# A change to a kernel

A Trainium2 kernel in Tile. Each change is traced through the code before it is run; then its result is given, and at the end why.

## The inputs

From the reference program:

~~~python
kernel_name = 'mk_prb_d1_jaxref_r8_3e673c'
~~~

The reference program's inputs, by name, type and shape:

~~~text
L0_attn_x: float32 [8, 512, 128]
L0_attn_ln_g: float32 [128]
L0_attn_ln_b: float32 [128]
L0_attn_combine_w: float32 [128, 256]
L0_attn_combine_b: float32 [128]
L0_attn_f_in_w: float32 [512, 128]
L0_attn_f_conv_w: float32 [256, 4]
L0_attn_f_conv_b: float32 [256]
L0_attn_f_x_w: float32 [40, 256]
L0_attn_f_dt_w: float32 [256, 8]
L0_attn_f_dt_b: float32 [256]
L0_attn_f_A_log: float32 [256, 16]
L0_attn_f_D: float32 [256]
L0_attn_f_out_w: float32 [128, 256]
L0_attn_b_in_w: float32 [512, 128]
L0_attn_b_conv_w: float32 [256, 4]
L0_attn_b_conv_b: float32 [256]
L0_attn_b_x_w: float32 [40, 256]
L0_attn_b_dt_w: float32 [256, 8]
L0_attn_b_dt_b: float32 [256]
L0_attn_b_A_log: float32 [256, 16]
L0_attn_b_D: float32 [256]
L0_attn_b_out_w: float32 [128, 256]
L0_ffn_router_w: float32 [8, 128]
L0_ffn_gate_w: float32 [8, 352, 128]
L0_ffn_up_w: float32 [8, 352, 128]
L0_ffn_down_w: float32 [8, 128, 352]
~~~

## The kernel

This version passes the check below.

~~~python
from collections import defaultdict
from contextlib import ExitStack
from types import SimpleNamespace
import concourse.bass as bass
import concourse.tile as tile
from concourse import mybir
from concourse._compat import with_exitstack
from concourse.masks import make_identity
F32 = mybir.dt.float32
BF16 = mybir.dt.bfloat16
I32 = mybir.dt.int32
AF = mybir.ActivationFunctionType
ALU = mybir.AluOpType
AX = mybir.AxisListType
P = 128
EPS = 1e-5
DIRS = ("f", "b")
L, D, DI, R, NS, KC, E = 512, 128, 256, 8, 16, 4, 8
NH, NJ = DI // P, L // P
BY_ACT = (1, 3, 5, 7, 9, 11, 13, 15)
FIRST_BY_ACT = (3, 5, 7, 11, 13, 15)
LAST_BY_ACT, LAST_C = BY_ACT + (4, 6, 10, 12, 14), (11, 13, 15)
ROWS, ROW_C, ROW_DT = 3 * NS, 64, 96
NX = ROW_DT + R
def columns():
    at, n = {}, 0
    fields = [("ln_g", 1), ("ln_b", 1), ("rout", E)]
    for d in DIRS:
        fields += [
            ((d, k), w) for k, w in (
                ("in", 2 * DI), ("conv_w", NH * KC), ("conv_b", NH), ("A_log", NH * NS),
                ("D", NH), ("x", NH * NX),
            )
        ]
    for d in DIRS:
        fields.append(((d, "out"), DI))
    fields += [("comb", 2 * D), ("dt", 2 * DI), ("comb_b", D)]
    for k, w in fields:
        at[k] = slice(n, n + w)
        n += w
    return at, n
@with_exitstack
def block_kernel(ctx: ExitStack, tc: tile.TileContext, a: dict, out: bass.AP):
    nc = tc.nc
    x = a["x"]
    NB = x.shape[0]
    NT = NB * NJ
    NC = a["expert_w"].shape[2] // (3 * P)
    NK = NT + E - 1
    PS = bass.MemoryType.PSUM
    def pool(name, bufs, **k):
        return ctx.enter_context(tc.tile_pool(name=name, bufs=bufs, **k))
    const, big, tmp = pool("const", 1), pool("big", 1), pool("tmp", 1)
    two, stp, rep, ffn = pool("two", 2), pool("stp", 4), pool("rep", 6), pool("ffn", 4)
    ps_y, ps_b = pool("ps_y", 1, space=PS), pool("ps_b", 4, space=PS)
    ps_mm = pool("ps_mm", 2, space=PS)
    dram = pool("dram", 1, space=bass.MemoryType.DRAM)
    def mm(shape, name):
        return ps_mm.tile(shape, F32, tag="mm", name=name)
    def term(shape, name):
        return ps_b.tile(shape, F32, tag="b", name=name)
    xt = big.tile([P, NT, D], F32, name="xt")
    at, width = columns()
    pk = const.tile([P, width], F32, name="pk")
    cuts = [0, at["f", "conv_w"].start, at["b", "in"].start, at["f", "out"].start, width]
    for b in range(NB):
        nc.sync.dma_start(
            xt[:, b * NJ : (b + 1) * NJ, :], x[b].rearrange("(j p) h -> p j h", p=P)
        )
    for lo, hi in zip(cuts, cuts[1:]):
        nc.scalar.dma_start(pk[:, lo:hi], a["pack"][:, lo:hi])
    def halves(k, n):
        return pk[:, at[k]].rearrange("p (h n) -> p h n", n=n)
    rout = pk[:, at["rout"]]
    comb = halves("comb", D)
    comb_b = pk[0:1, at["comb_b"]]
    w = {}
    for i, d in enumerate(DIRS):
        w[d, "in"] = pk[:, at[d, "in"]]
        w[d, "out"] = pk[:, at[d, "out"]]
        w[d, "dt"] = halves("dt", DI)[ROW_DT : NX + 1, i, :]
        for k, n in (("conv_w", KC), ("conv_b", 1), ("A_log", NS), ("D", 1), ("x", NX)):
            w[d, k] = halves((d, k), n)
    eps = const.tile([P, 1], F32, name="eps")
    nc.gpsimd.memset(eps, EPS)
    ident = const.tile([P, P], F32, name="ident")
    make_identity(nc, ident)
    exch = const.tile([P, P], F32, name="exch")
    nc.gpsimd.memset(exch, 0.0)
    nc.gpsimd.affine_select(
        out=exch, in_=exch, compare_op=ALU.not_equal, fill=1.0,
        base=-(P - 1), pattern=[[1, P]], channel_multiplier=1,
    )
    cdt = const.tile([P, L], F32, name="cdt")
    nc.gpsimd.memset(cdt[ROW_DT:], 1.0)
    before = const.tile([P, P], F32, name="before")
    nc.gpsimd.memset(before, 1.0)
    nc.gpsimd.affine_select(
        out=before, in_=before, compare_op=ALU.is_gt, fill=0.0,
        base=0, pattern=[[1, P]], channel_multiplier=-1,
    )
    ones = const.tile([P, P], F32, name="ones")
    nc.gpsimd.memset(ones, 1.0)
    ramp = const.tile([P, NK + 1], F32, name="ramp")
    nc.gpsimd.iota(
        ramp, pattern=[[1, NK + 1]], base=0, channel_multiplier=0,
        allow_small_or_imprecise_dtypes=True,
    )
    steps = const.tile([P, NT], F32, name="steps")
    nc.gpsimd.tensor_scalar_mul(steps, ramp[:, :NT], float(P))
    begins = const.tile([P, E], F32, name="begins")
    nc.gpsimd.memset(begins, 0.0)
    desc = const.tile([P, E], F32, name="desc")
    nc.gpsimd.iota(
        desc, pattern=[[-1, E]], base=E, channel_multiplier=0,
        allow_small_or_imprecise_dtypes=True,
    )
    sel = const.tile([ROWS, NS, P], BF16, name="sel")
    empty = const.tile([P, D + 1], F32, name="empty")
    nc.gpsimd.memset(empty, 0.0)
    nc.gpsimd.iota(
        empty[:, D:], pattern=[[0, 1]], base=NT * P, channel_multiplier=1,
        allow_small_or_imprecise_dtypes=True,
    )
    def weights(d):
        A = const.tile([P, NH, NS], F32, name=f"{d}_A")
        nc.scalar.activation(A, w[d, "A_log"], AF.Exp)
        nc.scalar.mul(A, A, -1.0)
        w[d, "A"] = A
        dd = const.tile([P, NH, P], F32, name=f"{d}_dd")
        for h in range(NH):
            nc.gpsimd.tensor_scalar_mul(dd[:, h, :], ident, w[d, "D"][:, h, :])
        w[d, "dd"] = dd
    def selector():
        nothing = const.tile([P, 1], F32, name="nothing")
        nc.vector.memset(nothing, 0.0)
        for k in range(3):
            nc.gpsimd.affine_select(
                out=sel,
                in_=sel if k else nothing[:ROWS].unsqueeze(2).to_broadcast([ROWS, NS, P]), compare_op=ALU.not_equal, fill=1.0,
                base=-k * NS, pattern=[[-1, NS], [0, P]], channel_multiplier=1,
            )
    def project_weights(d, di):
        mo = const.tile([P, NH, D], F32, name=f"{d}_mo")
        p = mm([P, NH, D], f"pm_{d}")
        for h in range(NH):
            nc.tensor.matmul(
                p[:, h, :], w[d, "out"][:, h * P : (h + 1) * P], comb[:, di, :],
                start=True, stop=True,
            )
        w[d, "mo"] = mo
        return lambda: nc.scalar.copy(mo, p)
    mv = const.tile([P, NT, 2], F32, name="mv")
    rs = const.tile([P, NT], F32, name="rs")
    rs2 = const.tile([P, NT], F32, name="rs2")
    var = const.tile([P, NT], F32, name="var")
    nw = const.tile([P, NT], F32, name="nw")
    xn = {}
    more = const.tile([P, NT], F32, name="more")
    less = const.tile([P, NT], F32, name="less")
    both = const.tile([P, NT], F32, name="both")
    off = const.tile([P, NT], F32, name="off")
    def stats(t):
        st = two.tile([P, 6], F32, tag="st", name=f"st_{t}", bufs=4)
        nc.vector.bn_stats(st, xt[:, t, :])
        nc.vector.bn_aggr(mv[:, t, :], st)
    def inverse_root(dst, src, bias):
        nc.scalar.activation(dst, src, AF.Ln, bias=bias)
        nc.scalar.activation(dst, dst, AF.Exp, scale=-0.5)
    def newton(eng, dst, src, tmp_):
        eng.tensor_mul(tmp_, dst, dst)
        eng.tensor_mul(tmp_, tmp_, src)
        eng.tensor_scalar(tmp_, tmp_, -0.5, 1.5, ALU.mult, ALU.add)
        eng.tensor_mul(dst, dst, tmp_)
    def roots(lo, hi):
        k = slice(lo, hi)
        eng = nc.gpsimd if lo else nc.vector
        eng.tensor_scalar_add(var[:, k], mv[:, k, 1], EPS)
        yield
        inverse_root(rs[:, k], mv[:, k, 1], eps)
        yield
        newton(eng, rs[:, k], var[:, k], nw[:, k])
        eng.tensor_mul(less[:, k], mv[:, k, 0], rs[:, k])
        eng.tensor_scalar_mul(less[:, k], less[:, k], -1.0)
        eng.tensor_scalar_add(more[:, k], rs[:, k], 1.0)
        eng.tensor_mul(var[:, k], rs[:, k], rs[:, k])
        eng.tensor_mul(var[:, k], var[:, k], mv[:, k, 1])
        eng.tensor_scalar_add(var[:, k], var[:, k], EPS)
        yield
        inverse_root(rs2[:, k], var[:, k], 0.0)
        yield
        newton(eng, rs2[:, k], var[:, k], nw[:, k])
        eng.tensor_mul(both[:, k], rs[:, k], rs2[:, k])
        eng.tensor_mul(off[:, k], less[:, k], rs2[:, k])
    def first_norm(t):
        if t % 8 == 0:
            xn[t // 8] = ffn.tile([P, 8, D + 1], F32, tag="we", name=f"xn_{t}", bufs=5)
            nc.gpsimd.iota(
                xn[t // 8][:, :, D], pattern=[[P, 8]], base=t * P, channel_multiplier=1,
                allow_small_or_imprecise_dtypes=True,
            )
        dst = xn[t // 8][:, t % 8, :D]
        if t >= NJ and t % 2:
            nc.gpsimd.tensor_scalar(
                dst, xt[:, t, :], rs[:, t : t + 1], less[:, t : t + 1], ALU.mult, ALU.add
            )
        else:
            nc.scalar.activation(
                dst, xt[:, t, :], AF.Identity, bias=less[:, t : t + 1], scale=rs[:, t : t + 1]
            )
    GROUP = 4
    M = {}
    def logits(b):
        if b == 0:
            room = ffn.tile([P, GROUP * NC * P], F32, tag="g", name="room", bufs=1)
            for i, k in enumerate(("pl", "hot", "num", "rank")):
                M[k] = room[:, i * NT * E : (i + 1) * NT * E]
            M["past"] = room[:, 4 * NT * E :]
            for k in ("pl", "hot", "rank"):
                M[k] = M[k].rearrange("p (t e) -> p t e", e=E)
        p = M["pt", b] = mm([P, L], f"pt_{b}")
        for j in range(NJ):
            nc.tensor.transpose(
                p[:, j * P : (j + 1) * P], xn[b // 2][:, b % 2 * NJ + j, :D], ident
            )
    def turned(b):
        M["xnT", b] = two.tile([P, L], F32, name=f"xnT_{b}", tag="xnT", bufs=1)
        nc.scalar.copy(M["xnT", b], M["pt", b])
    def logits_mm(b):
        p = M["pl", b] = mm([P, NJ, E], f"pl_{b}")
        for j in range(NJ):
            nc.tensor.matmul(
                p[:, j, :], M["xnT", b][:, j * P : (j + 1) * P], rout, start=True, stop=True
            )
    def logits_end(b):
        nc.scalar.copy(M["pl"][:, b * NJ : (b + 1) * NJ, :], M["pl", b])
    def arrange():
        pl = M["pl"]
        def largest(src):
            mx = mm([P, NT], "mx")
            nc.vector.tensor_reduce(mx, src, AX.X, ALU.max)
            return mx.unsqueeze(2).to_broadcast([P, NT, E])
        hot = M["hot"]
        nc.vector.tensor_tensor(hot, pl, largest(pl), ALU.is_equal)
        yield
        nc.gpsimd.tensor_mul(hot, hot, desc.unsqueeze(1).to_broadcast([P, NT, E]))
        yield
        nc.vector.tensor_tensor(hot, hot, largest(hot), ALU.is_equal)
        yield
        flat = hot.rearrange("p t e -> p (t e)")
        p = mm([P, 2, NT, E], "p_rank")
        for i, m in enumerate((before, ones)):
            nc.tensor.matmul(
                p[:, i].rearrange("p t e -> p (t e)"), m, flat, start=True, stop=True
            )
        yield
        num, rank = M["num"].rearrange("p (e t) -> p e t", e=E), M["rank"]
        nc.scalar.copy(num, p[:, 1].rearrange("p t e -> p e t"))
        nc.scalar.copy(rank, p[:, 0])
        yield
        run = M["pl"].rearrange("p t e -> p (t e)").rearrange("p (e t) -> p e t", e=E)
        for e in range(E):
            nc.vector.tensor_tensor_scan(
                run[:, e, :], ones[:, :NT], p[:, 1, :, e], 0.0, ALU.mult, ALU.add
            )
        yield
        small = mm([P, 3, E], "small")
        count, tiles, ends = (small[:, i] for i in range(3))
        nc.vector.tensor_copy(count, run[:, :, NT - 1])
        over = M["past"][:, : E * NT].rearrange("p (e t) -> p e t", e=E)
        nc.vector.tensor_tensor(
            over, count.unsqueeze(2).to_broadcast([P, E, NT]),
            steps.unsqueeze(1).to_broadcast([P, E, NT]), ALU.is_gt,
        )
        nc.vector.tensor_reduce(tiles, over, AX.X, ALU.add)
        nc.vector.tensor_tensor_scan(ends, ones[:, :E], tiles, 0.0, ALU.mult, ALU.add)
        n = E - 1
        nc.vector.tensor_scalar_mul(begins[:, 1:], ends[:, :n], float(P))
        past = M["past"][:, : (NK + 1) * n].rearrange("p (k e) -> p k e", e=n)
        nc.vector.tensor_tensor(
            past, ramp.unsqueeze(2).to_broadcast([P, NK + 1, n]),
            ends[:, :n].unsqueeze(1).to_broadcast([P, NK + 1, n]), ALU.is_ge,
        )
        whose = const.tile([P, NK + 1], F32, name="whose")
        nc.vector.tensor_reduce(whose, past, AX.X, ALU.add)
        M["whose"] = const.tile([P, NK + 1], I32, name="whose_i")
        yield
        nc.gpsimd.tensor_copy(M["whose"], whose)
        nc.gpsimd.tensor_sub(run, run, num)
        nc.gpsimd.tensor_add(run, run, begins.unsqueeze(2).to_broadcast([P, E, NT]))
        nc.gpsimd.tensor_add(rank, rank, run.rearrange("p e t -> p t e"))
        nc.gpsimd.tensor_mul(rank, rank, hot)
        yield
        mx = const.tile([P, NT], F32, name="mx")
        nc.vector.tensor_reduce(mx, rank, AX.X, ALU.add)
        yield
        M["row"] = const.tile([P, NT], I32, name="row_i")
        nc.gpsimd.tensor_copy(M["row"], mx)
    sorted_in = dram.tile([NK * P, D + 1], F32, name="sorted_in")
    by_token = dram.tile([(NT + 1) * P, D], F32, name="by_token")
    def clear(k):
        n = min(GROUP, NK - k)
        nc.sync.dma_start(
            sorted_in[k * P : (k + n) * P, :].rearrange("(k p) h -> p k h", p=P),
            empty.unsqueeze(1).to_broadcast([P, n, D + 1]),
        )
    def scatter(t):
        i = nc.gpsimd.indirect_dma_start(
            sorted_in[:, :], bass.IndirectOffsetOnAxis(ap=M["row"][:, t : t + 1], axis=0),
            xn[t // 8][:, t % 8, :], None,
        )
        tc.add_to_no_dep_group("scatter", i.ins)
    T, G = {}, {}
    def expert_load(k):
        e = nc.sync.value_load(M["whose"][0:1, k : k + 1], min_val=0, max_val=E - 1)
        T[k] = ffn.tile([P, 3, NC, P], F32, tag="we", name=f"we_{k}", bufs=5)
        nc.sync.dma_start(
            T[k].rearrange("p g c i -> p (g c i)"),
            a["expert_w"][bass.ds(e, 1), :, :].rearrange("o p k -> p (o k)"),
        )
    def rows_of(ks, t):
        return t[ks[0] * P : (ks[-1] + 1) * P, :].rearrange("(k p) h -> p k h", p=P)
    def tokens_load(ks):
        t = G[ks[0], "x"] = ffn.tile(
            [P, GROUP, D + 1], F32, tag="xe", name=f"xe_{ks[0]}", bufs=1
        )
        nc.sync.dma_start(t[:, : len(ks), :], rows_of(ks, sorted_in))
    def expert_in(ks):
        p = G[ks[0], "p"] = mm([P, GROUP, P], f"pxe_{ks[0]}")
        for i in range(len(ks)):
            nc.tensor.transpose(p[:, i, :], G[ks[0], "x"][:, i, :D], ident)
    def expert_in_end(ks):
        t = ffn.tile([P, GROUP, P], F32, tag="xeT", name=f"xeT_{ks[0]}", bufs=1)
        nc.scalar.copy(t[:, : len(ks)], G[ks[0], "p"][:, : len(ks)])
        G[ks[0], "xT"] = t
        G[ks[0], "to"] = two.tile([P, GROUP], I32, tag="to", name=f"to_{ks[0]}")
        nc.gpsimd.tensor_copy(G[ks[0], "to"][:, : len(ks)], G[ks[0], "x"][:, : len(ks), D])
    def pieces(ks, b):
        return range(4 * b, min(4 * b + 4, len(ks) * NC))
    def expert_mm(ks, b, which):
        p = G[ks[0], which, b] = mm([P, 4, P], f"pg_{ks[0]}{which}{b}")
        for q in pieces(ks, b):
            i, c = divmod(q, NC)
            nc.tensor.matmul(
                p[:, q - 4 * b, :], T[ks[i]][:, which, c, :], G[ks[0], "xT"][:, i, :],
                start=True, stop=True,
            )
    def part_of_g(ks, b):
        q = pieces(ks, b)
        g = G[ks[0], "g"].rearrange("p k c i -> p (k c) i")
        return g[:, q[0] : q[-1] + 1], len(q)
    def expert_gate_end(ks, b):
        if b == 0:
            G[ks[0], "g"] = ffn.tile(
                [P, GROUP, NC, P], F32, tag="g", name=f"g_{ks[0]}", bufs=1
            )
        g, n = part_of_g(ks, b)
        nc.scalar.copy(g, G[ks[0], 0, b][:, :n])
    def expert_silu(ks):
        g = G[ks[0], "g"][:, : len(ks)]
        nc.scalar.activation(g, g, AF.Silu)
    def expert_up_end(ks, b):
        g, n = part_of_g(ks, b)
        nc.vector.tensor_mul(g, g, G[ks[0], 1, b][:, :n])
    def expert_down(ks, part):
        if part == 0:
            G[ks[0], "p"] = mm([P, GROUP, D], f"pde_{ks[0]}")
        p = G[ks[0], "p"]
        for i, k in list(enumerate(ks))[2 * part : 2 * part + 2]:
            for c in range(NC):
                nc.tensor.matmul(
                    p[:, i, :], G[ks[0], "g"][:, i, c, :], T[k][:, 2, c, :],
                    start=(c == 0), stop=(c == NC - 1),
                )
    def expert_down_end(ks):
        ye = ffn.tile([P, GROUP, D], F32, tag="ye", name=f"ye_{ks[0]}", bufs=1)
        nc.scalar.copy(ye[:, : len(ks)], G[ks[0], "p"][:, : len(ks)])
        G[ks[0], "y"] = ye
    def send(ks, i):
        d = nc.gpsimd.indirect_dma_start(
            by_token[:, :],
            bass.IndirectOffsetOnAxis(ap=G[ks[0], "to"][:, i : i + 1], axis=0),
            G[ks[0], "y"][:, i, :], None,
        )
        tc.add_to_no_dep_group("send", d.ins)
    def fetch(b):
        t = G["out", b] = ffn.tile(
            [P, NJ, D], F32, tag=("xe", "xeT", "ye")[b % 3], name=f"moe_{b}", bufs=1
        )
        nc.sync.dma_start(
            t, by_token[b * L : (b + 1) * L, :].rearrange("(j p) h -> p j h", p=P)
        )
    def fetch_end(b):
        xs = xt[:, b * NJ : (b + 1) * NJ, :]
        nc.gpsimd.tensor_add(xs, xs, G["out", b])
    units = [(b, d) for b in range(NB) for d in DIRS]
    S = {}
    C = [{} for _ in units]
    def prepare(v):
        b, d = units[v]
        eng = nc.gpsimd if v else nc.vector
        here = v in (1, 3, 4, 5)
        ends_log = v in (4, 5)
        bank = mm if v else term
        c = C[v]
        cw, cb = w[d, "conv_w"], w[d, "conv_b"]
        def norm():
            S[b] = tmp.tile([P, NJ, D], F32, tag="xm", name=f"xm_{b}")
            for j in range(NJ):
                t = b * NJ + j
                nc.scalar.activation(
                    S[b][:, j, :], xt[:, t, :], AF.Identity,
                    bias=off[:, t : t + 1], scale=both[:, t : t + 1],
                )
        def residual():
            for t in range(b * NJ, (b + 1) * NJ):
                nc.gpsimd.tensor_scalar(
                    xt[:, t, :], xt[:, t, :], more[:, t : t + 1], less[:, t : t + 1],
                    ALU.mult, ALU.add,
                )
        def turn():
            p = c["p"] = bank([P, L], f"ptm_{v}")
            for j in range(NJ):
                dst = p[:, j * P : (j + 1) * P]
                if d == "f":
                    nc.tensor.transpose(dst, S[b][:, j, :], ident)
                else:
                    nc.tensor.matmul(dst, S[b][:, NJ - 1 - j, :], exch, start=True, stop=True)
        def turn_end():
            c["xin"] = tmp.tile([P, L], F32, name=f"xin_{v}", tag="xin")
            nc.scalar.activation(
                c["xin"], c["p"], AF.Identity, bias=pk[:, at["ln_b"]], scale=pk[:, at["ln_g"]]
            )
        def inner(h):
            p = c["pi", h] = bank([P, L], f"pi_{v}{h}")
            nc.tensor.matmul(
                p, w[d, "in"][:, h * P : (h + 1) * P], c["xin"], start=True, stop=True
            )
        def inner_end(h):
            if h == 0:
                c["acc"] = tmp.tile([P, NH, L], F32, tag="q", name=f"acc_{v}")
            nc.scalar.activation(
                c["acc"][:, h, :], c["pi", h], AF.Identity,
                bias=cb[:, h, :], scale=cw[:, h, KC - 1 : KC],
            )
        def conv(hs=range(NH)):
            for k in range(1, KC):
                for h in hs:
                    nc.vector.scalar_tensor_tensor(
                        c["acc"][:, h, k:], c["pi", h][:, : L - k],
                        cw[:, h, KC - 1 - k : KC - k], c["acc"][:, h, k:], ALU.mult, ALU.add,
                    )
        def gates(k):
            p = c["pz", k] = bank([P, 2, DI], f"pz_{v}{k}")
            for j in range(2):
                t = (k * 2 + j) * P
                nc.tensor.matmul(
                    p[:, j, :], c["xin"][:, t : t + P], w[d, "in"][:, DI:],
                    start=True, stop=True,
                )
        def silu():
            c["z"] = two.tile([P, NJ, DI], F32, tag="z", name=f"z_{v}")
            c["u"] = two.tile([P, NH, L], F32, tag="u", name=f"u_{v}")
            for h in range(NH):
                nc.scalar.activation(c["u"][:, h, :], c["acc"][:, h, :], AF.Silu)
            for k in range(2):
                nc.scalar.activation(c["z"][:, 2 * k : 2 * k + 2, :], c["pz", k], AF.Silu)
        def after_silu():
            nc.scalar.preload_act_table_set("natural_log_exp_and_others")
        def proj():
            p = c["px"] = bank([P, L], f"px_{v}")
            for h in range(NH):
                nc.tensor.matmul(
                    p[:NX], w[d, "x"][:, h, :], c["u"][:, h, :],
                    start=(h == 0), stop=(h == NH - 1),
                )
        def tokens_b():
            p = c["pbt"] = bank([P, NJ, NS], f"pbt_{v}")
            for j in range(NJ):
                nc.tensor.transpose(
                    p[:, j, :], cdt[:NS, j * P : (j + 1) * P], ident[:NS, :NS]
                )
        def proj_end():
            nc.scalar.copy(cdt[:NX], c["px"][:NX])
            c["cd"] = dram.tile([NS, L], F32, tag="cd", name=f"cd_{v}", bufs=3)
            nc.sync.dma_start(c["cd"], cdt[ROW_C : ROW_C + NS])
            c["bc"] = two.tile([ROWS, L], BF16, tag="bc", name=f"bc_{v}")
            c["rest"] = tmp.tile([2 * NS, L], F32, tag="rest", name=f"rest_{v}")
            nc.scalar.copy(c["bc"], c["px"][:ROWS])
        def tokens_b_end():
            c["bt"] = two.tile([P, NJ, NS], F32, tag="bt", name=f"bt_{v}")
            nc.scalar.copy(c["bt"], c["pbt"])
        def split(k):
            m = (2 - k) * NS
            src = c["rest"] if k else cdt
            eng.tensor_sub(c["rest"][:m], src[:m], c["bc"][:m])
        def split_end(k):
            m = (2 - k) * NS
            nc.scalar.copy(c["bc"][:m], c["rest"][:m])
        def steps_of(h):
            p = c["pd", h] = bank([P, L], f"pd_{v}{h}")
            nc.tensor.matmul(
                p, w[d, "dt"][:, h * P : (h + 1) * P], cdt[ROW_DT : NX + 1],
                start=True, stop=True,
            )
        def size(h):
            if h == 0:
                c["q"] = tmp.tile([P, NH, L], F32, tag="q", name=f"q_{v}")
            nc.scalar.activation(c["q"][:, h, :], c["pd", h], AF.Abs)
        def powers(k=slice(0, NH)):
            if k.start == 0:
                c["ln"] = tmp.tile([P, NH, L], F32, tag="yt", name=f"ln_{v}")
            q = c["q"][:, k]
            nc.scalar.activation(q, q, AF.Exp, scale=-1.0)
            nc.scalar.activation(c["ln"][:, k], q, AF.Ln, bias=1.0)
        def lost(k=slice(0, NH)):
            if k.start == 0:
                c["w"] = tmp.tile([P, NH, L], F32, tag="w", name=f"w_{v}")
            if v == 0:
                nc.vector.tensor_scalar(
                    c["w"][:, k], c["q"][:, k], 1.0, 1.0, ALU.add, ALU.subtract
                )
            else:
                nc.vector.scalar_tensor_tensor(
                    c["w"], c["q"], 1.0,
                    c["one"].unsqueeze(2).to_broadcast([P, NH, L]), ALU.add, ALU.subtract,
                )
        def one():
            c["one"] = mm([P, 1], f"one_{v}")
            nc.tensor.matmul(c["one"], ones[0:1, :], ones[0:1, 0:1], start=True, stop=True)
        def log1p(k=slice(0, NH)):
            x, y = c["w"][:, k], c["ln"][:, k]
            eng.tensor_sub(x, c["q"][:, k], x)
            if not ends_log:
                eng.tensor_add(x, x, y)
        def delta(h):
            if h == 0:
                c["delta"] = two.tile([P, NH, L], F32, tag="delta", name=f"delta_{v}")
                c["du"] = two.tile([P, NH, L], F32, tag="du", name=f"du_{v}")
            p, dst = c["pd", h], c["delta"][:, h, :]
            nc.vector.scalar_tensor_tensor(
                p if here else dst, p, 0.0, c["w"][:, h, :], ALU.max, ALU.add
            )
            if ends_log:
                nc.vector.tensor_add(p, p, c["ln"][:, h, :])
            if here:
                nc.vector.tensor_mul(c["du"][:, h, :], p, c["u"][:, h, :])
                nc.scalar.copy(dst, p)
        def times_u(h):
            if not here:
                eng.tensor_mul(c["du"][:, h, :], c["delta"][:, h, :], c["u"][:, h, :])
        def tokens_du(h):
            p = c["pdu", h] = mm([P, NJ, P], f"pdu_{v}{h}")
            for j in range(NJ):
                nc.tensor.transpose(
                    p[:, j, :], c["du"][:, h, j * P : (j + 1) * P], ident
                )
        def tokens_du_end(h):
            if h == 0:
                c["dut"] = two.tile([P, NJ, DI], F32, tag="dut", name=f"dut_{v}")
            nc.scalar.copy(c["dut"][:, :, h * P : (h + 1) * P], c["pdu", h])
        do = lambda f, *k: lambda: f(*k)
        if v == 0:
            return SimpleNamespace(**{
                k: f for k, f in locals().items() if callable(f)
            })
        first = [(-4 if v == 2 else -6, "ev2", norm), (0, "ev", residual)] if d == "f" else []
        return first + [
            (-1, "pe", turn), (0, "ev", turn_end),
            (0, "pe", do(inner, 0)), (0, "pe", do(inner, 1)),
            (1, "ev", do(inner_end, 0)), (1, "ev", do(inner_end, 1)),
            (2, "dv", conv),
            (2, "pe", do(gates, 0)), (2, "pe", do(gates, 1)),
            (3, "ev2", silu), (3, "ev2", after_silu),
            (4, "pe", proj), (5, "ev", proj_end),
            (5, "pe", tokens_b), (6, "ev", tokens_b_end),
            (6, "pe", do(steps_of, 0)), (6, "pe", do(steps_of, 1)),
            (7, "ev", do(size, 0)), (7, "ev", do(size, 1)),
            (6, "ev", do(split, 0)), (8, "ev2", do(split_end, 0)),
            (9, "ev2", do(split, 1)), (11, "ev2", do(split_end, 1)),
            (7, "ev", powers), (7, "pe", one), (8, "dv", lost), (9, "ev", log1p),
            (10, "pe", do(steps_of, 0)), (11, "dv", do(delta, 0)),
            (11, "pe", do(steps_of, 1)), (12, "dv", do(delta, 1)),
            (12, "ev", do(times_u, 0)), (13, "ev", do(times_u, 1)),
            (12, "pe", do(tokens_du, 0)), (13, "ev", do(tokens_du_end, 0)),
            (13, "pe", do(tokens_du, 1)), (14, "ev", do(tokens_du_end, 1)),
        ]
    K = defaultdict(dict)
    NSTEP = len(units) * NS
    def part(s):
        u, n = divmod(s, NS)
        return units[u], n, C[u], K[s]
    def by_act(s):
        sets = {0: FIRST_BY_ACT, len(units) - 1: LAST_BY_ACT}
        return s % NS in sets.get(s // NS, BY_ACT)
    def c_in_psum(s):
        return s >= NSTEP - NS and s % NS in LAST_C
    def decay(s):
        if s >= NSTEP:
            return
        (b, d), n, c, k = part(s)
        k["dA"] = stp.tile([P, NH, L], F32, tag="dA", name=f"dA_{s}")
        for h in range(NH):
            nc.scalar.activation(
                k["dA"][:, h, :], c["delta"][:, h, :], AF.Exp,
                scale=w[d, "A"][:, h, n : n + 1],
            )
        if c_in_psum(s):
            return
        k["cs"] = rep.tile([P, L], F32, tag="cs", name=f"cs_{s}")
        nc.sync.dma_start(k["cs"], c["cd"][n : n + 1, :].to_broadcast([P, L]))
    def scaled(s):
        if s >= NSTEP or not by_act(s):
            return
        _, n, c, k = part(s)
        k["dbt"] = two.tile([P, NJ, DI], F32, tag="dbt", name=f"dbt_{s}")
        for j in range(NJ):
            nc.scalar.activation(
                k["dbt"][:, j, :], c["dut"][:, j, :], AF.Copy,
                scale=c["bt"][:, j, n : n + 1],
            )
    def spread(s, h):
        if s >= NSTEP:
            return
        _, n, c, k = part(s)
        k["b", h] = ps_b.tile([P, L], F32, tag="b", name=f"b_{s}{h}")
        if by_act(s):
            for j in range(NJ):
                nc.tensor.transpose(
                    k["b", h][:, j * P : (j + 1) * P],
                    k["dbt"][:, j, h * P : (h + 1) * P], ident,
                )
        elif h == 0:
            nc.tensor.matmul(k["b", 0], sel[:, n, :], c["bc"], start=True, stop=True)
    def product(s, h):
        if s >= NSTEP or by_act(s):
            return
        _, n, c, k = part(s)
        nc.vector.tensor_mul(k["b", h], c["du"][:, h, :], k["b", 0])
    def scan(s, h):
        _, n, c, k = part(s)
        if h == 0:
            k["hs"] = stp.tile([P, NH, L], F32, tag="hs", name=f"hs_{s}", bufs=6)
        nc.vector.tensor_tensor_scan(
            k["hs"][:, h, :], k["dA"][:, h, :], k["b", h], 0.0, ALU.mult, ALU.add
        )
    def spread_c(s):
        if s >= NSTEP or not c_in_psum(s):
            return
        n, k = s % NS, K[s]
        k["cs"] = mm([P, L], f"c_{s}")
        row = slice(ROW_C, ROW_C + NS)
        nc.tensor.matmul(
            k["cs"], ident[row, ROW_C + n : ROW_C + n + 1].to_broadcast([NS, P]), cdt[row],
            start=True, stop=True,
        )
    def times_c(s):
        k = K[s]
        if c_in_psum(s):
            for h in range(NH):
                nc.vector.tensor_mul(k["hs"][:, h, :], k["hs"][:, h, :], k["cs"])
        else:
            nc.gpsimd.tensor_mul(
                k["hs"], k["hs"], k["cs"].unsqueeze(1).to_broadcast([P, NH, L])
            )
    def sum_up(s):
        if not 0 <= s < NSTEP:
            return
        (b, d), n, c, k = part(s)
        if n == 0:
            c["py"] = ps_y.tile([P, NJ, DI], F32, tag="y", name=f"py_{s}")
        def add_up(j, h, block, weight, **kw):
            nc.tensor.matmul(
                c["py"][:, j, h * P : (h + 1) * P],
                block[:, h, j * P : (j + 1) * P], weight, skip_group_check=True, **kw,
            )
        for h in range(NH):
            for j in range(NJ):
                add_up(
                    j, h, k["hs"], ident, is_transpose=True,
                    start=(n == 0 and j % (NJ // 2) == 0 and h == 0), stop=(n == NS - 1),
                )
        if 0 <= n - 5 < NJ * NH:
            j, h = divmod(n - 5, NH)
            add_up(j, h, c["u"], w[d, "dd"][:, h, :], start=False, stop=False)
        del K[s]
    def conclude(v):
        b, d = units[v]
        c = C[v]
        def gate(ks=range(0, NJ, 2)):
            if "yt" not in c:
                c["yt"] = tmp.tile([P, NJ, DI], F32, tag="yt", name=f"yt_{v}")
            for k in ks:
                nc.vector.tensor_mul(
                    c["yt"][:, k : k + 2], c["py"][:, k : k + 2], c["z"][:, k : k + 2]
                )
        def turned(dst, j, h):
            if d == "f":
                nc.tensor.transpose(dst, c["yt"][:, j, h * P : (h + 1) * P], ident)
            else:
                nc.tensor.matmul(
                    dst, c["yt"][:, NJ - 1 - j, h * P : (h + 1) * P], exch,
                    start=True, stop=True,
                )
        def block(y, h, j):
            return y[:, h, j, :] if len(y.shape) == 4 else y[:, h, j * P : (j + 1) * P]
        def back(h):
            p = c["pyb", h] = mm([P, L], f"pyb_{v}{h}")
            for j in range(NJ):
                turned(p[:, j * P : (j + 1) * P], j, h)
        def back_end(h):
            if h == 0:
                c["y"] = tmp.tile([P, NH, L], F32, tag="y", name=f"y_{v}")
            nc.scalar.copy(c["y"][:, h, :], c["pyb", h])
        def project(js=range(NJ), whole=True):
            if whole or js[0] == 0:
                c["po"] = mm([P, NJ, D], f"po_{v}_{js[0]}")
            p = c["po"]
            for j in js:
                for h in range(NH):
                    nc.tensor.matmul(
                        p[:, j, :], block(c["y"], h, j), w[d, "mo"][:, h, :],
                        start=(h == 0 and (d == "b" or j == js[0])),
                        stop=(d == "b" and h == NH - 1), skip_group_check=(d == "f"),
                    )
            if d == "f":
                nc.tensor.matmul(
                    p[:, js[0] : js[-1] + 1, :], ones[0:1, :],
                    comb_b.unsqueeze(1).to_broadcast([1, len(js), D]),
                    start=False, stop=True, skip_group_check=True,
                )
        def total(js=range(NJ)):
            xs = xt[:, b * NJ + js[0] : b * NJ + js[-1] + 1, :]
            nc.vector.tensor_add(xs, c["po"][:, js[0] : js[-1] + 1], xs)
        def by_pairs():
            y = tmp.tile([P, NJ, NH, P], F32, tag="y", name=f"y_{v}")
            c["y"] = y.rearrange("p j h t -> p h j t")
            pairs = [range(k, k + 2) for k in range(0, NJ, 2)]
            for i, js in enumerate(pairs):
                gate((NJ - 2 - js[0],) if d == "b" else (js[0],))
                p = c["pyb", i] = mm([P, 2, NH, P], f"pyb_{v}{i}")
                for j in js:
                    for h in range(NH):
                        turned(p[:, j - js[0], h, :], j, h)
                copy = nc.scalar.copy if i == 0 else nc.vector.tensor_copy
                copy(y[:, js[0] : js[-1] + 1], p)
            for js in pairs:
                project(js)
                total(js)
                nc.sync.dma_start(
                    out[b].rearrange("(j p) h -> p j h", p=P)[:, js[0] : js[-1] + 1, :],
                    xt[:, b * NJ + js[0] : b * NJ + js[-1] + 1, :],
                )
        if v == len(units) - 1:
            return [(2, "dv", by_pairs)]
        do = lambda f, *k: lambda: f(*k)
        return [
            (2, "dv", gate),
            (3, "pe2", do(back, 0)), (4, "ev", do(back_end, 0)),
            (4, "pe2", do(back, 1)), (5, "ev", do(back_end, 1)),
            (7, "pe", do(project, range(2), False)),
            (8, "pe", do(project, range(2, NJ), False)), (9, "dv", total),
        ]
    def store(b):
        nc.sync.dma_start(
            out[b].rearrange("(j p) h -> p j h", p=P), xt[:, b * NJ : (b + 1) * NJ, :]
        )
    plan = defaultdict(list)
    def add(step, kind, f):
        plan[step, kind].append(f)
    def run(step, kind):
        for f in plan.pop((step, kind), ()):
            f()
    first = prepare(0)
    for v in range(1, len(units)):
        for n, kind, f in prepare(v):
            add((v - 1) * NS + n, kind, f)
    for v in range(len(units)):
        for n, kind, f in conclude(v):
            add((v + 1) * NS + n, kind, f)
    XN = (0, 9, 11, 13, NS, NS + 4, NS + 7, NS + 9)
    for t in range(NJ, NT):
        add(XN[t // NJ], "ev2", lambda t=t: first_norm(t))
    for t in range(NJ):
        add(0, "ev2", lambda t=t: first_norm(t))
    add(1, "ev", first.residual)
    add(3, "ev2", lambda: weights("b"))
    for b in range(NB):
        m = (7, 10, 12, 14, NS + 2, NS + 8, NS + 9, NS + 11)[b]
        add(m, "pe2", lambda b=b: logits(b))
        add(m + 1, "ev2", lambda b=b: turned(b))
        m = (8, 11, 13, 15, NS + 5, NS + 9, NS + 10, NS + 12)[b]
        add(m, "pe2", lambda b=b: logits_mm(b))
        add(m + 1, "ev2", lambda b=b: logits_end(b))
    o = NS + 13
    order_of = arrange()
    for i, kind in (
        (0, "dv"), (1, "ev"), (1, "dv"), (1, "pe2"), (2, "ev2"), (2, "dv"),
        (3, "dv"), (4, "ev"), (4, "dv"), (5, "ev"),
    ):
        add(o + i, kind, lambda: next(order_of, None))
    for i in range(NT):
        add(o + 6 + i * 37 // NT, "ev", lambda i=i: scatter(i))
    begin = 4
    groups = [list(range(k, min(k + GROUP, NK))) for k in range(0, NK, GROUP)]
    for g, ks in enumerate(groups):
        o = (begin + g) * NS
        for i, k in enumerate(ks):
            add(o + (10, 12, 12, 13)[i], "ev", lambda k=k: expert_load(k))
        for b in range(-(-len(ks) * NC // 4)):
            m = o + (13, 14, 14)[b]
            add(m, "pe2", lambda ks=ks, b=b: expert_mm(ks, b, 0))
            add(m + 1, "ev", lambda ks=ks, b=b: expert_gate_end(ks, b))
            m = o + NS + (3, 5, 8)[b]
            add(m, "pe2", lambda ks=ks, b=b: expert_mm(ks, b, 1))
            add(m + 1, "dv", lambda ks=ks, b=b: expert_up_end(ks, b))
        add(o + 9, "ev", lambda ks=ks: tokens_load(ks))
        add(o + 12, "pe2", lambda ks=ks: expert_in(ks))
        add(o + 13, "ev", lambda ks=ks: expert_in_end(ks))
        add(o + NS + 3, "ev", lambda ks=ks: expert_silu(ks))
        for h in range(2):
            add(o + NS + 10 + h, "pe2", lambda ks=ks, h=h: expert_down(ks, h))
        add(o + NS + 12, "late", lambda ks=ks: expert_down_end(ks))
        for i in range(len(ks)):
            at_ = 2 * NS + 2 + i // 2 if g < len(groups) - 1 else NS + 13 + i
            add(o + at_, "ev2", lambda ks=ks, i=i: send(ks, i))
    o = (begin + len(groups)) * NS + NS + 1
    for b in range(NB):
        add(o + b, "ev", lambda b=b: fetch(b))
        add(o + 3 + b, "ev", lambda b=b: fetch_end(b))
        if b < NB - 1:
            add(max(o + 4 + b, (2 * b + 2) * NS + 10), "ev", lambda b=b: store(b))
    for k in range(0, NK, GROUP):
        add(3 + k // GROUP, "ev", lambda k=k: clear(k))
    for t in range(NJ):
        stats(t)
    nc.scalar.preload_act_table_set("natural_log_exp_and_others")
    for _ in roots(0, NJ):
        pass
    weights("f")
    selector()
    ends = [project_weights(d, di) for di, d in enumerate(DIRS)]
    first.norm()
    first.turn()
    first.turn_end()
    for end in ends:
        end()
    for t in range(NJ, 5 * NJ):
        stats(t)
    for h in range(NH):
        first.inner(h)
        first.inner_end(h)
        first.conv((h,))
    for h in range(NH):
        first.gates(h)
    for t in range(5 * NJ, NT):
        stats(t)
    rest_of = roots(NJ, NT)
    first.silu()
    first.after_silu()
    next(rest_of)
    first.proj()
    first.proj_end()
    first.tokens_b()
    next(rest_of)
    first.split(0)
    first.split_end(0)
    next(rest_of)
    AHEAD = 3
    for h in range(NH):
        k = slice(h, h + 1)
        first.steps_of(h)
        first.size(h)
        first.powers(k)
        if h == 0:
            first.split(1)
            first.split_end(1)
            first.tokens_b_end()
        first.lost(k)
        first.log1p(k)
        first.delta(h)
        first.times_u(h)
    for _ in rest_of:
        pass
    for h in range(NH):
        spread(0, h)
    decay(0)
    product(0, 1)
    product(0, 0)
    for h in range(NH):
        first.tokens_du(h)
    decay(1)
    for h in range(NH):
        first.tokens_du_end(h)
    scaled(1)
    for h in range(NH):
        spread(1, h)
    decay(2)
    scaled(2)
    run(-1, "pe")
    for s in range(NSTEP + 3):
        run(s, "ev")
        run(s, "ev2")
        decay(s + AHEAD)
        scaled(s + 3)
        run(s, "late")
        if s < NSTEP:
            scan(s, 0)
            product(s + 1, 1)
            product(s + 1, 0)
            spread(s + 2, 0)
            scan(s, 1)
            times_c(s)
        if s % NS != 2:
            sum_up(s - 3)
        if s % NS == 1:
            sum_up(s - 2)
        if s < NSTEP:
            spread(s + 2, 1)
        spread_c(s + 1)
        run(s, "dv")
        run(s, "pe")
        run(s, "pe2")
    assert not plan
def kernel(**inputs):
    import numpy as np
    import concourse.bacc as bacc
    from concourse.bass_utils import run_bass_kernel_spmd
    pre, ff = "L0_attn_", "L0_ffn_"
    src = {"x": inputs[pre + "x"]}
    dtype = src["x"].dtype
    at, width = columns()
    pack = np.zeros((P, width), dtype)
    def put(key, v):
        pack[:, at[key]] = np.asarray(v).reshape(P, -1)
    def by_half(v):
        v = np.asarray(v)
        return v.reshape(NH, P, -1).transpose(1, 0, 2)
    put("ln_g", inputs[pre + "ln_g"])
    put("ln_b", inputs[pre + "ln_b"])
    put("rout", np.asarray(inputs[ff + "router_w"]).T)
    put("comb", np.asarray(inputs[pre + "combine_w"]).T.reshape(2, P, D).transpose(1, 0, 2))
    for i, d in enumerate(DIRS):
        v = {k: np.asarray(inputs[f"{pre}{d}_{k}"]) for k in (
            "in_w", "conv_w", "conv_b", "x_w", "dt_w", "dt_b", "A_log", "D", "out_w"
        )}
        put((d, "in"), v["in_w"].T)
        for k in ("conv_w", "conv_b", "A_log", "D"):
            put((d, k), by_half(v[k]))
        put((d, "out"), v["out_w"])
        xw = np.zeros((DI, NX), dtype)
        for k in range(3):
            xw[:, k * NS : (k + 1) * NS] = v["x_w"][R : R + NS].T
        xw[:, ROW_C : ROW_C + NS] = v["x_w"][R + NS :].T
        xw[:, ROW_DT:] = v["x_w"][:R].T
        put((d, "x"), by_half(xw))
        c = slice(at["dt"].start + i * DI, at["dt"].start + (i + 1) * DI)
        pack[ROW_DT:NX, c] = v["dt_w"].T
        pack[NX, c] = v["dt_b"]
    pack[0, at["comb_b"]] = inputs[pre + "combine_b"]
    src["pack"] = pack
    gate, up, down = (np.asarray(inputs[ff + k]) for k in ("gate_w", "up_w", "down_w"))
    n_e, I, H = gate.shape
    n = -(-I // P)
    ew = np.zeros((n_e, P, 3, n, P), gate.dtype)
    ew[:, :, 0].reshape(n_e, P, n * P)[..., :I] = gate.transpose(0, 2, 1)
    ew[:, :, 1].reshape(n_e, P, n * P)[..., :I] = up.transpose(0, 2, 1)
    for c in range(n):
        piece = down[:, :, c * P : (c + 1) * P].transpose(0, 2, 1)
        ew[:, : piece.shape[1], 2, c] = piece
    src["expert_w"] = ew.reshape(n_e, P, -1)
    nc = bacc.Bacc("TRN2", target_bir_lowering=False, num_devices=1)
    arrays, aps = {}, {}
    for name, v in src.items():
        arrays[f"in_{name}"] = v = np.ascontiguousarray(v)
        aps[name] = nc.dram_tensor(
            f"in_{name}", v.shape, mybir.dt.from_np(v.dtype), kind="ExternalInput"
        ).ap()
    out = nc.dram_tensor("out", src["x"].shape, F32, kind="ExternalOutput").ap()
    with tile.TileContext(nc, schedule_with_timeline_sim=True) as tc:
        with tc.manual_schedule():
            block_kernel(tc, aps, out)
    r = run_bass_kernel_spmd(nc, [arrays], core_ids=[0])
    return r.results[0]["out"]
~~~

## The check

Each version is built for the chip and then run in the instruction-level simulator with its race detector on. The run must end, and the outputs must be finite and agree with the reference within bounds. A version can fail by a data race, a semaphore race, a deadlock, NaN or inf, wrong values, a read of memory that it has not written, or a refusal by the build. The simulator fills memory that was never written with NaN and refuses most reads of bytes that still belong to an earlier tile. Tile gives a tile its slot at its first write; tiles of one tag take their slots in the order in which the code first writes them, while other ready work may be reordered; a deadlock over slots is found when the kernel is built.

## Change 1, to the kernel above

~~~diff
--- before.py
+++ after.py
@@ -570,14 +570,14 @@
             (0, "pe", do(inner, 0)), (0, "pe", do(inner, 1)),
             (1, "ev", do(inner_end, 0)), (1, "ev", do(inner_end, 1)),
             (2, "dv", conv),
-            (2, "pe", do(gates, 0)), (2, "pe", do(gates, 1)),
-            (3, "ev2", silu), (3, "ev2", after_silu),
-            (4, "pe", proj), (5, "ev", proj_end),
-            (5, "pe", tokens_b), (6, "ev", tokens_b_end),
+            (3, "pe", do(gates, 0)), (3, "pe", do(gates, 1)),
+            (4, "ev2", silu), (4, "ev2", after_silu),
+            (5, "pe", proj), (6, "ev", proj_end),
+            (7, "pe", tokens_b), (8, "ev", tokens_b_end),
             (6, "pe", do(steps_of, 0)), (6, "pe", do(steps_of, 1)),
             (7, "ev", do(size, 0)), (7, "ev", do(size, 1)),
-            (6, "ev", do(split, 0)), (8, "ev2", do(split_end, 0)),
-            (9, "ev2", do(split, 1)), (11, "ev2", do(split_end, 1)),
+            (7, "ev", do(split, 0)), (9, "ev2", do(split_end, 0)),
+            (10, "ev2", do(split, 1)), (12, "ev2", do(split_end, 1)),
             (7, "ev", powers), (7, "pe", one), (8, "dv", lost), (9, "ev", log1p),
             (10, "pe", do(steps_of, 0)), (11, "dv", do(delta, 0)),
             (11, "pe", do(steps_of, 1)), (12, "dv", do(delta, 1)),
@@ -811,13 +811,13 @@
             m = o + (13, 14, 14)[b]
             add(m, "pe2", lambda ks=ks, b=b: expert_mm(ks, b, 0))
             add(m + 1, "ev", lambda ks=ks, b=b: expert_gate_end(ks, b))
-            m = o + NS + (3, 5, 8)[b]
+            m = o + NS + (4, 5, 8)[b]
             add(m, "pe2", lambda ks=ks, b=b: expert_mm(ks, b, 1))
             add(m + 1, "dv", lambda ks=ks, b=b: expert_up_end(ks, b))
         add(o + 9, "ev", lambda ks=ks: tokens_load(ks))
         add(o + 12, "pe2", lambda ks=ks: expert_in(ks))
         add(o + 13, "ev", lambda ks=ks: expert_in_end(ks))
-        add(o + NS + 3, "ev", lambda ks=ks: expert_silu(ks))
+        add(o + NS + 4, "ev", lambda ks=ks: expert_silu(ks))
         for h in range(2):
             add(o + NS + 10 + h, "pe2", lambda ks=ks, h=h: expert_down(ks, h))
         add(o + NS + 12, "late", lambda ks=ks: expert_down_end(ks))
~~~

### Trace

1. The diff, hunk by hunk.
 - `gates` moves from step 2 to step 3 ("pe"). It writes `pz_{v}0` and `pz_{v}1`, two PSUM tiles of tag "mm" for v ≥ 1.
 - `silu` and `after_silu` move from 3 to 4 ("ev2"). They read `acc` and `pz`, and write `z` and `u`.
 - `proj` moves 4→5 and `proj_end` 5→6 (tile `px`, `cdt`, `bc`, `rest`, DRAM `cd`). `tokens_b` moves 5→7 and `tokens_b_end` 6→8 (`pbt`, `bt`).
 - `split` and `split_end` each move one step later: 7, 9, 10, 12.
 - The expert hunk moves the `up` product with b=0 from 3 to 4, its `expert_up_end` from 4 to 5, and `expert_silu` from 3 to 4.
 - No shape, operand or tag changes. What changes is order, so the scarce resource is `ps_mm = pool("ps_mm", 2, space=PS)`: two slots of tag "mm".

2. Order inside one trip of the main loop: "ev", "ev2", "late", scans, sums, "dv", "pe", "pe2". The whole kernel is traced under `tc.manual_schedule()`. Lists keep insertion order: `prepare` first, then `conclude`, norms, logits, experts.

3. `cdt` has one buffer. Who reads it, and when? `proj_end` fills `cdt[:NX]` at step 6 "ev". `steps_of` at 6 "pe" reads it later in the same trip. `split(0)` at 7 "ev" and `tokens_b` at 7 "pe" follow, and the second `steps_of` pair is at 10 and 11. The next unit's write comes 16 steps later. Every read still sees its own unit's values.

4. `bc` and `rest`: `proj_end` at 6 writes `bc[:48]` from `px`. `split(0)` at 7 forms `rest[:32] = cdt - bc`, and `split_end(0)` at 9 puts that into `bc[:32]`. `split(1)` at 10 subtracts again over 16 rows, and `split_end(1)` at 12 stores them. The first use for the next unit is `spread(s + 2, 0)` at local step 14, after 12. The values are unchanged.

5. `bt` arrives at 8. `scaled(s + 3)` touches n=0 at local 13 (not in `BY_ACT`) and n=1 at 14. That is late enough. `u` from `silu` at 4 is read by `proj` at 5 and, from 11 on, by `delta` or `times_u`. `acc` (tag "q", one slot) is last read by `silu` at 4, and `q_v` first written by `size` at 7. `xin` is last read by `gates` at 3, and the next unit's is written at 16.

6. Expert order: gate pieces are copied by 16 at the latest ("ev", offset 15). `expert_silu` runs at NS+4 "ev", and the first `expert_up_end` at NS+5 "dv". SiLU still comes before the multiplication.

7. Now the "mm" slots, first trips: v=1, base 0. At 0 `pi_10` and `pi_11` are written, last read by `conv` at 2 "dv". At 3 "pe" `pz_10` and `pz_11` are written, read by `silu` at 4 "ev2". No `conclude` falls in this unit and the first `logits` is at 7, so nothing else asks at step 3. At 5 `px`; at 6 "pe" `pd_10`, `pd_11`, after `proj_end` at 6 "ev".

8. Step 7 for v=1: "pe" writes `pbt` and `one`, then "pe2" asks for `pt_0`, a third tile. Does this lock? `pt_0` waits for `pbt`'s reader `tokens_b_end`, at 8 "ev". The reader of `pt_0`, `turned(0)`, is at 8 "ev2", behind it on ScalarE. `tokens_b_end` needs only `pbt`, already issued on TensorE. TensorE waits a little, but there is no cycle. For v ≥ 2 the third tile at 7 is `po`, read at 9 "dv", which resolves the same way.

9. A middle trip: v=2, base 16. `conclude(0)` has the same base: `add((v + 1) * NS + n, ...)` gives 16+n, and `prepare(2)` has (2−1)·16+n. At step 18 "dv" `conv` frees `pi_20` and `pi_21`; "pe2" writes `pt_4`, read by `turned(4)` at 19 "ev2". At 19 "pe" come `pz_20` and `pz_21`, filling both slots. At 19 "pe2" comes `back(0)` of unit 0: `c["pyb", h] = mm([P, L], ...)`, from `(3, "pe2", do(back, 0))`, which the diff leaves alone.

10. Who releases a slot for `pyb_00`? The only holders are `pz_20` and `pz_21`, whose only reader is `silu` at step 20 "ev2". Who reads `pyb_00`? `(4, "ev", do(back_end, 0))`, `nc.scalar.copy`, at step 20 "ev". Both are ScalarE instructions, and "ev" runs before "ev2". In written order:
 - ScalarE: `back_end(0)` waits for TensorE's `back(0)`.
 - TensorE: `back(0)` waits for a slot, hence for `silu`'s read of `pz_20`.
 - ScalarE: `silu` stands behind `back_end(0)`.
 The Trainium skill's PSUM page says the ScalarE queue is strict FIFO, so once emitted in this order nothing can pass `back_end(0)`. That is a closed cycle.

11. Did the earlier order have it? There `silu` was at 19 "ev2", before `back(0)` at 19 "pe2", so both `pz` slots had their release already ahead. The third request there, `pt_4` at 18 "pe2", was read by `turned(4)`, listed after `silu` in the same "ev2" list, so it did not close a cycle. The shift of `gates` and `silu` by one, without `back`, is what inverts the order.

12. Could another order escape it? If the scheduler were free to put `silu` ahead of `back_end(0)`, the cycle would open: `silu` needs only `acc`, `pz` and slots of `z` and `u` that are free (`z_0` is last read by `gate` at 18 "dv"; `u_0` by the sums of unit 0). `manual_schedule` suggests the written order, but its code is not printed.

13. Remaining units: the same meeting recurs for every v ≥ 2. The expert piece b=0 at 4 "pe2" with `pyb1` makes two tiles, read at 5 "ev" and 5 "dv" before `px` at 5 "pe", so that part fits.

14. Weighing: data flow and values hold throughout steps 3 to 6. The one fault is the slot cycle at step 19/20, met on the written order and avoidable only if ScalarE work is reordered. The forecast is a deadlock over the "mm" slots, reported while building.

Verdict before the run: it deadlocks (chance of passing: 20 in 100).

### Result

The version deadlocked.

~~~text
DeadlockException: Deadlock detected!
Tile pyb_00_1186 (needed by I-1187, InstMatmult from kernel.py::699) is waiting for a slot of tag 'mm' of pool 'ps_mm' (bufs=2); all of that tag's slots are held by pz_20_1180, pz_21_1183.
If the tiles on a line above must be live at the same time, raise bufs= for their tag or give some of them another tag.
  line 980, in kernel: with tile.TileContext(nc, schedule_with_timeline_sim=True) as tc:
~~~

## Trying a fix

Step 10 found this: `pyb_00` waits with `ps_mm` (bufs=2) held by `pz_20` and `pz_21`. A repair can put their reader, `silu`, before `back_end(0)` on ScalarE. Moving only `silu` to "ev" does so and leaves `after_silu` behind `expert_silu`.

~~~diff
--- before.py
+++ after.py
@@ -572,5 +572,5 @@
             (2, "dv", conv),
             (3, "pe", do(gates, 0)), (3, "pe", do(gates, 1)),
-            (4, "ev2", silu), (4, "ev2", after_silu),
+            (4, "ev", silu), (4, "ev2", after_silu),
             (5, "pe", proj), (6, "ev", proj_end),
             (7, "pe", tokens_b), (8, "ev", tokens_b_end),
~~~

All `prepare` entries are added before the `conclude` entries, so `silu` now precedes `back_end(0)` in the same "ev" list and frees both `pz` slots without needing `pyb`. The remaining risk is step 7, where `pbt`, `one` and `po` ask for two slots; `tokens_b_end` at 8 "ev" releases `pbt` and waits only on earlier TensorE work. The expert tiles at 4 and 5 also find readers that do not wait on them. A pass is likely. Chance of passing: 88 in 100.

The patched version passed the check.

The pass confirms that `silu` in "ev" ends the slot cycle in the build, and that the build gets through the requests after it, `po` at step 7 and the expert tiles included; the patched version was not run on a chip. The patch cures the fault. It keeps every step of the change. On ScalarE it gives up only the places of `back_end(0)` and, in trips that have one, `expert_silu` ahead of `silu`. Moving `back_end(0)` to (4, "ev2") would likely do too.

## Why change 1 failed

A tile of a full tag gets its slot only when an earlier tile's last use (here `silu`'s read) is done, so that use must not stand, on an in-order engine, behind a reader of the waiting tile. The slot count comes from the code; in-order ScalarE comes from the PSUM page. That the builder keeps the written order is likely, as the code of `manual_schedule` is not printed.

On a chip. The build stops while the instructions are being ordered, so no program exists and nothing reaches a chip.

The trace in hindsight. The forecast was right. Step 10 decided it, and step 11 rightly explains why the earlier placement was safe. Step 12 left open whether ScalarE work might be reordered, since the code of `manual_schedule` is not printed; the result settles that the build did not escape the cycle. Of the requests that steps 8 and 13 called harmless, `pt_0` at trip 7 comes before `pz_20` in the order of tag "mm", so it had got its slot, as step 8 said. `po` of unit 0 at trip 23 and the tiles of step 13 come after `pyb_00`, where the first build stopped; the patched version, which leaves their steps as they were, built and ran past them.

To carry over. When a schedule change moves writers or readers of tiles that share the slots of one tag, list the tag's requests in order. For each request that finds the tag full, check that the last use which frees its slot does not itself wait for the requesting tile, through data or through the order of an in-order engine. Where that last use and a reader of the waiting tile are on the same in-order engine, the last use must come first.
